# A change to a kernel

A Trainium2 kernel in raw Bass. Each change is traced through the code before it is run; then its result is given, and at the end why.

## The inputs

From the reference program:

~~~python
kernel_name = 'mk_dlrm_tower_d1_rec_r8_09a21f'
~~~

The reference program's inputs, by name, type and shape:

~~~text
dense_ctx: float32 [1024, 16]
ids: int32 [1024, 32]
tbl_0: float32 [1000, 64]
tbl_1: float32 [1000, 64]
tbl_2: float32 [12500, 64]
tbl_3: float32 [1250, 64]
tbl_4: float32 [125000, 64]
tbl_5: float32 [125000, 64]
tbl_6: float32 [1000, 64]
tbl_7: float32 [1250, 64]
tbl_8: float32 [125000, 64]
tbl_9: float32 [1000, 64]
tbl_10: float32 [12500, 64]
tbl_11: float32 [12500, 64]
tbl_12: float32 [1000, 64]
tbl_13: float32 [1250, 64]
tbl_14: float32 [1250, 64]
tbl_15: float32 [1250, 64]
tbl_16: float32 [12500, 64]
tbl_17: float32 [12500, 64]
tbl_18: float32 [1250, 64]
tbl_19: float32 [1000, 64]
tbl_20: float32 [1250, 64]
tbl_21: float32 [12500, 64]
tbl_22: float32 [12500, 64]
tbl_23: float32 [1000, 64]
tbl_24: float32 [1250, 64]
tbl_25: float32 [1250, 64]
tbl_26: float32 [12500, 64]
tbl_27: float32 [1000, 64]
tbl_28: float32 [1000, 64]
tbl_29: float32 [1000, 64]
tbl_30: float32 [1000, 64]
tbl_31: float32 [1000, 64]
W_top1: float32 [512, 512]
b_top1: float32 [512]
W_top2: float32 [512, 256]
b_top2: float32 [256]
W_top3: float32 [256, 1]
L0_rec_W: float32 [496, 64, 64]
~~~

## The kernel

This version passes the check below.

~~~python
from contextlib import ExitStack
import numpy as np
import concourse.bass as bass
from concourse import mybir
ALU = mybir.AluOpType
ACT = mybir.ActivationFunctionType
AX = mybir.AxisListType
F32 = mybir.dt.float32
P = 128
B = 1024
F = 32
D = 64
FP = F // 2
BANK = 512
QB = 256
QT = QB // P
TILES = B // P
UNITS = [(0, 1), (1, 2), (3, 2), (5, 2), (7, 1)]
LAST = len(UNITS) - 1
NPAIR = F * (F - 1) // 2
NCTX = 16
CHUNKS = 4
SUMS = 64
H1, H2 = 512, 256
MLP_SUMS = H1 // P + H2 // P + 1
RING = 3
LAG = 2
TURN = 8
COLUMN_PRODS = 6
ROW_PRODS = 5
FIRST_BATCHES = [2, 1, 1, 1, 1, 1, 1, 2, 2, 2, 2]
LAST_BATCHES = [4, 2, 2, 2, 2, 2, 1, 1]
MLP_STAGES = [("zT", 0), ("layer1", 0), ("layer1", 1), ("layer1", 2), ("layer1", 3), ("layer2", 0), ("layer2", 1), ("layer3", 0)]
MLP_APART = 6
X_WAIT, MLP_WAIT = 8, 24
NARROW, WORK, OWN, SUM, SET, TRANSPOSE, LAYER, SWITCH, RELOAD = 0.69, 0.85, 1.85, 0.2, 0.15, 0.12, 1.72, 0.1, 0.12
MULTIPLY, ROWSUM_DVE, ROWSUM_ACT, ROWSUM_POOL, COPY, RELU, SIGNAL = 1.26, 1.3, 3.9, 4.8, 0.6, 0.47, 0.12
GATHER_FIRST, GATHER, LANDING, W_FIRST, W_PAIR = 3.5, 1.25, 6.0, 6.0, 0.1
ACT_SLACK, DVE_SLACK, MARGIN, NEAR, POOL_AFTER = 0.5, 1.0, 0.6, 0.3, 4
def first_pair(i):
    return sum(F - 1 - a for a in range(i))
def pair(i, j):
    return first_pair(i) + j - i - 1
def w_base(m):
    return sum(F - 2 * a for a in range(m))
W_COLUMNS = w_base(FP)
def row_chunks(m):
    return [] if m > 10 else {3: [12, 8], 2: [12, 7], 1: [12, 8], 0: [12, 7]}.get(m, [12])
def column_groups(m):
    return [k for k in range(m + 1, FP) if not any(c <= k < c + 4 for c in row_chunks(m))]
ROW_UNITS = [(m, c) for m in range(FP - 1, -1, -1) for c in row_chunks(m)]
def tiles(u):
    return UNITS[u][1]
def make_slots():
    slots, single = [], None
    for m in range(FP - 1, -1, -1):
        ks = column_groups(m)
        if m % 8 == 0:
            slots.append(m)
        if len(ks) % 2:
            if single is None:
                single = (m, ks[-1])
            else:
                slots.append((single, (m, ks[-1])))
                single = None
            ks = ks[:-1]
        slots += [((m, k), (m, k + 1)) for k in reversed(ks[::2])]
    return slots
SLOTS = make_slots()
def least_field(x):
    return min(m for m, k in x[2]) if x[0] == "columns" else x[3] if x[0] == "rows" else x[2]
def make_work():
    columns, rows = [], []
    for u in range(len(UNITS)):
        columns += [("own", u, slot) if isinstance(slot, int) else ("columns", u, slot) for slot in SLOTS]
        rows += [("rows", u, t, m, c) for m, c in ROW_UNITS for t in range(tiles(u))]
    return columns, rows
def by_rows(x):
    return x[0] == "rows"
COLUMN_PIECES, ROW_PIECES = [[sum(x[1] < u for x in pieces) for u in range(len(UNITS) + 1)] for pieces in make_work()]
GATHERS = 2 * FP * TILES
AHEAD, APART, LAG = 44, 1.02, 4
FIRST_AHEAD, FIRST_APART = 16, 0.5
W1_BEFORE = [96, 100, 104, 108]
def first_gather(u, m):
    return 2 * FP * UNITS[u][0] + 2 * tiles(u) * (FP - 1 - m)
WITHIN = [sum(x[1] == 0 and least_field(x) >= FP - n for pieces in make_work() for x in pieces) for n in range(FP + 1)]
def pieces_before(g):
    n = int(max((g - AHEAD) * APART, (g - FIRST_AHEAD) * FIRST_APART if g < 2 * FP else 0))
    if g // 2 - LAG <= FP:
        n = min(n, WITHIN[max(0, g // 2 - LAG)])
    return max(0, n)
def z_row(v):
    return 32 * (v % 4) + 2 * (v % SUMS // 4)
def w1_rows():
    index = np.zeros((P, CHUNKS), np.int32)
    for a, slot in enumerate(SLOTS):
        if isinstance(slot, int):
            for g in range(4):
                for r in (0, 1):
                    m = slot + 2 * g + 1 - r
                    index[z_row(2 * a + g // 2) + r, g % 2] = pair(2 * m, 2 * m + 1)
            continue
        for half, (m, k) in enumerate(slot):
            for odd in (0, 1):
                for j in (0, 1):
                    index[z_row(2 * a + odd) + j, half] = pair(2 * m + odd, 2 * k + j)
    of = np.zeros(2 * P, np.int32)
    for n, (m, c) in enumerate(ROW_UNITS):
        for odd in (0, 1):
            for j in range(8):
                of[16 * n + 8 * odd + j] = pair(2 * m + odd, 2 * c + j)
    of[2 * P - NCTX:] = NPAIR + np.arange(NCTX)
    index[:, 2:] = of.reshape(2, P).T
    return index
def make_batches():
    batches = []
    for u in range(len(UNITS)):
        m = FP
        for n in {0: FIRST_BATCHES, LAST: LAST_BATCHES}.get(u, [2] * (FP // 2)):
            batches.append((u, list(range(m - 1, m - 1 - n, -1))))
            m -= n
    return batches
class Order:
    def __init__(self):
        self.columns, self.rows = make_work()
        self.batches = make_batches()
        self.plan, self.work = [], []
        self.pe = self.dve = self.act = self.pool = self.bank = 0.0
        self.fill, self.held, self.x_work = None, False, 0
        self.end, self.gathered = [], []
        self.left = [0.0] * RING
        self.column_work, self.row_work, self.waiting = [], [], []
        self.row_end, self.sum_end, self.z_end = {}, {}, {}
        self.sums = self.batch = 0
        self.x_ready = {}
        self.mlp, self.stage, self.mlp_ready, self.mlp_work = 0, 0, 0.0, -99
        self.w_ready, t = {}, W_FIRST
        for m in range(FP - 1, -1, -1):
            t += (2 * (F - 1 - 2 * m) - 1) * W_PAIR
            self.w_ready[m] = t
    def done(self, u):
        return len(self.column_work) >= COLUMN_PIECES[u + 1] and len(self.row_work) >= ROW_PIECES[u + 1]
    def landed(self, u, m):
        last = first_gather(u, m) + 2 * tiles(u) - 1
        return self.gathered[last] + LANDING if self.gathers_until(last + 1) else None
    def gathers_until(self, end):
        while len(self.gathered) < end:
            g = len(self.gathered)
            begin = self.gathered[-1] if g else GATHER_FIRST
            if g in W1_BEFORE:
                begin += GATHER
            for u in range(2, len(UNITS)):
                if g == first_gather(u, FP - 1):
                    if not self.done(u - 2):
                        return False
                    begin = max(begin, max(e for e, x in zip(self.end, self.work) if x[1] <= u - 2) + SIGNAL)
            n = pieces_before(g)
            if n > len(self.end):
                return False
            if n:
                begin = max(begin, self.end[n - 1] + SIGNAL)
            self.gathered.append(begin + GATHER)
        return True
    def on_pe(self, what, begin, length):
        late = begin > self.pe + 0.01
        self.pe = max(begin, self.pe) + (SWITCH if what != self.fill else RELOAD if late else 0) + length
        self.fill = what
    def on_act(self, length):
        self.act = max(self.act, self.pe + SIGNAL) + length
        return self.act
    def by_act(self, n):
        self.act = max(self.act, self.end[self.row_work[n]] + SIGNAL) + ROWSUM_ACT
        self.row_end[n] = self.act
        self.plan += [("rowsum0", self.row_work[n]), ("rowsum1", self.row_work[n])]
    def by_dve(self, n):
        self.dve = max(self.dve, self.end[self.row_work[n]] + SIGNAL) + ROWSUM_DVE
        self.row_end[n] = self.dve
        self.plan.append(("rowsum", self.row_work[n]))
    def by_pool(self, n):
        self.pool = max(self.pool, self.end[self.row_work[n]] + SIGNAL) + ROWSUM_POOL
        self.row_end[n] = self.pool
        self.plan.append(("poolsum", self.row_work[n]))
    def sum_rows(self, now, limit):
        gathered = self.landed(LAST, 0)
        while self.waiting:
            ready = self.end[self.row_work[self.waiting[0]]] + SIGNAL
            if max(self.act, ready) <= now + ACT_SLACK:
                self.by_act(self.waiting.pop(0))
            elif gathered is not None and max(self.pool, gathered - POOL_AFTER, ready) <= now + ACT_SLACK:
                self.by_pool(self.waiting.pop(0))
            elif max(self.dve, ready) + ROWSUM_DVE <= limit + DVE_SLACK:
                self.by_dve(self.waiting.pop(0))
            else:
                return
    def force_rows(self):
        n = self.waiting.pop(0)
        ready = self.end[self.row_work[n]] + SIGNAL
        (self.by_dve if max(self.dve, ready) + ROWSUM_DVE <= max(self.act, ready) + ROWSUM_ACT else self.by_act)(n)
    def x_candidate(self):
        if self.batch < len(self.batches) and not self.held:
            q, fields = self.batches[self.batch]
            rows = self.landed(q, fields[-1])
            if rows is not None:
                return max(rows, self.bank) + SIGNAL
        return None
    def sum_candidate(self):
        a = self.sums // 2
        if a + TURN // 2 > len(self.column_work) or self.end[self.column_work[a + TURN // 2 - 1]] + SIGNAL > self.pe + NEAR:
            return None
        i = self.sums // SUMS
        if i and self.sums % SUMS == SUMS - TURN and (self.mlp, self.stage) < (i - 1, 5):
            return None
        return max(self.pe, self.z_end[i - 1] + SIGNAL) if self.sums % SUMS == 0 and i else self.pe
    def mlp_candidate(self):
        u = self.mlp
        if u > LAST or u == LAST and self.stage:
            return None
        what, n = MLP_STAGES[self.stage]
        if what == "zT":
            pieces = ROW_PIECES[u + 1]
            if len(self.row_work) < pieces or any(r < pieces for r in self.waiting):
                return None
            ready = max(self.row_end[r] for r in range(pieces))
        elif (what, n) == ("layer1", 0):
            if u not in self.z_end or not self.gathers_until(W1_BEFORE[-1] + 1):
                return None
            ready = max(self.z_end[u], self.mlp_ready, self.gathered[W1_BEFORE[-1]] + LANDING)
        else:
            ready = self.mlp_ready
        if n % 2 == 0 and what != "zT":
            if len(self.work) - self.mlp_work < MLP_APART and len(self.work) < len(self.columns) + len(self.rows):
                return None
            ready = max(ready, self.bank)
        return max(ready + SIGNAL + NEAR, self.pe)
    def column_candidate(self):
        n = len(self.column_work)
        if n == len(self.columns) or n >= COLUMN_PRODS and 2 * (n - COLUMN_PRODS) + 1 not in self.sum_end:
            return None
        kind, q, of = self.columns[n]
        ms = [m for m, k in of] if kind == "columns" else range(of, of + 8)
        if (q, min(ms)) not in self.x_ready:
            return None
        ready = max(self.x_ready[q, min(ms)], self.left[len(self.work) % RING]) + SIGNAL
        return max([self.pe, ready] + [self.w_ready[m] for m in ms])
    def row_candidate(self):
        n = len(self.row_work)
        if n == len(self.rows):
            return None
        q, m = self.rows[n][1], least_field(self.rows[n])
        a = len(self.column_work)
        if (q, m) not in self.x_ready or a < len(self.columns) and q > self.columns[a][1] + 1 \
                or q - 2 > self.mlp or q - 2 == self.mlp and self.stage == 0:
            return None
        ready = max(self.x_ready[q, m], self.left[len(self.work) % RING]) + SIGNAL
        if n >= ROW_PRODS:
            if n - ROW_PRODS not in self.row_end:
                return None
            ready = max(ready, self.row_end[n - ROW_PRODS] - WORK)
        return max(self.pe, ready, self.w_ready[m])
    def take_x(self, begin):
        q, fields = self.batches[self.batch]
        self.on_pe("x", begin, SET + tiles(q) * len(fields) * TRANSPOSE)
        self.plan.append(("x", self.batch))
        self.bank = self.on_act(COPY)
        for m in fields:
            self.x_ready[q, m] = self.bank
        self.batch += 1
    def take_sum(self, begin):
        self.on_pe("sum", begin, TURN * SUM * tiles(self.sums // SUMS) / QT)
        for v in range(self.sums, self.sums + TURN):
            self.plan.append(("sum", v))
            self.sum_end[v] = self.pe
        self.sums += TURN
        if self.sums % SUMS == 0:
            self.z_end[self.sums // SUMS - 1] = self.on_act(COPY)
    def take_mlp(self, begin):
        what, n = MLP_STAGES[self.stage]
        layer = LAYER * tiles(self.mlp) / QT
        self.on_pe("x", begin, {"zT": SET + 4 * TRANSPOSE, "layer3": layer / 2}.get(what, layer))
        self.plan.append((what, self.mlp if what == "zT" else (self.mlp, n)))
        self.held = what not in ("zT", "layer3") and n % 2 == 0
        if not self.held:
            self.bank = self.mlp_ready = self.on_act(COPY if what in ("zT", "layer3") else 2 * RELU)
            self.mlp_work = len(self.work)
        else:
            self.mlp_ready = self.pe
        self.stage += 1
        if self.stage == len(MLP_STAGES):
            self.mlp, self.stage = self.mlp + 1, 0
    def take_work(self, x, begin):
        share = 1 if by_rows(x) else tiles(x[1]) / QT
        length = (OWN if x[0] == "own" else WORK) * share
        self.on_pe(x[0] == "own", begin, length)
        self.sum_rows(max(begin, self.pe - length), self.pe + SIGNAL)
        w, n = len(self.work), len(self.row_work)
        begin = max(self.dve, self.pe + SIGNAL)
        if by_rows(x) and n >= ROW_PRODS:
            begin = max(begin, self.row_end[n - ROW_PRODS])
        self.dve = begin + (2 if x[0] == "own" else 1) * (MULTIPLY if share == 1 else NARROW)
        self.work.append(x)
        self.end.append(self.dve)
        self.left[w % RING] = self.dve
        self.plan.append(("work", w))
        if by_rows(x):
            self.waiting.append(n)
            self.row_work.append(w)
        else:
            self.column_work.append(w)
    def place(self, x, taken, until):
        u = x[1]
        return u + (taken - until[u]) / (until[u + 1] - until[u])
    def next(self):
        found = {"x": self.x_candidate(), "sum": self.sum_candidate(), "mlp": self.mlp_candidate(),
                 "row": self.row_candidate(), "column": self.column_candidate()}
        found = {what: begin for what, begin in found.items() if begin is not None}
        if not found:
            if self.waiting:
                self.force_rows()
                return True
            return False
        delay = {what: begin + (MARGIN if what == "x" else 0) for what, begin in found.items()}
        soon = max(self.pe + NEAR / 2, min(delay.values()) + NEAR / 6)
        found = {what: begin for what, begin in found.items() if delay[what] <= soon}
        work = "row" in found or "column" in found
        if work and self.fill not in ("sum", "x"):
            if len(self.work) - self.x_work < X_WAIT and self.batch > len(FIRST_BATCHES):
                found.pop("x", None)
            if len(self.work) - self.mlp_work < MLP_WAIT:
                found.pop("mlp", None)
        if "x" in found:
            self.take_x(found["x"])
            self.x_work = len(self.work)
        elif "sum" in found:
            self.take_sum(found["sum"])
        elif "mlp" in found:
            self.take_mlp(found["mlp"])
        else:
            a, n = len(self.column_work), len(self.row_work)
            if "row" in found and ("column" not in found or self.place(self.rows[n], n, ROW_PIECES)
                                   <= self.place(self.columns[a], a, COLUMN_PIECES)):
                self.take_work(self.rows[n], found["row"])
            else:
                self.take_work(self.columns[a], found["column"])
        return True
def make_plan():
    order = Order()
    while order.next():
        pass
    plan = order.plan
    assert len(order.work) == COLUMN_PIECES[-1] + ROW_PIECES[-1]
    if ("zT", LAST) not in plan:
        plan.append(("zT", LAST))
    plan += [("layer1", (LAST, n)) for n in range(4)] + [("layer2", (LAST, n)) for n in range(2)] + [("layer3", (LAST, 0))]
    for n in (0, 1):
        first = next(w for w, x in enumerate(order.work) if x[0] == "own" and x[2] == 8 - 8 * n)
        plan.insert(plan.index(("work", first - 3)), ("wT", n))
    return plan, order.work, order.batches
def dlrm_tower(nc, dense_ctx, ids, tables, W, W1, b1, W2, b2, W3, w1_index, out):
    plan, work, batches = make_plan()
    ctx = ExitStack()
    with ctx:
        def sb(name, shape, dt=F32):
            return ctx.enter_context(nc.sbuf_tensor(name, shape, dt))
        def sem(name):
            return ctx.enter_context(nc.semaphore(name))
        ids_sb = sb("ids_sb", [P, TILES, F], mybir.dt.int32)
        w1_index_sb = sb("w1_index_sb", [P, CHUNKS], mybir.dt.int32)
        rows = sb("rows", [P, 2 * QT, F * D])
        w_sb = sb("w_sb", [P, W_COLUMNS, D])
        X = sb("X", [P, 2 * FP, QB])
        column_products = sb("column_products", [P, COLUMN_PRODS, 2, BANK])
        row_products = sb("row_products", [P, ROW_PRODS, 2, BANK])
        ident = sb("ident", [P, P])
        ones_window = sb("ones_window", [P, 62])
        z_nat = sb("z_nat", [P, 2 * QT, 2 * P])
        z = sb("z", [P, CHUNKS, QB])
        h1 = sb("h1", [P, H1 // P, QB])
        h2 = sb("h2", [P, H2 // P, QB])
        y = sb("y", [1, QB])
        w1_sb = sb("w1_sb", [P, CHUNKS, H1])
        w2_sb = sb("w2_sb", [P, H1 // P, H2])
        w3_sb = sb("w3_sb", [P, H2 // P])
        b1_sb = sb("b1_sb", [P, H1 // P])
        b2_sb = sb("b2_sb", [P, H2 // P])
        left = ctx.enter_context(nc.psum_tensor("left", [P, RING, 2, BANK], F32))
        turned = ctx.enter_context(nc.psum_tensor("turned", [P, BANK], F32))
        z_sum = ctx.enter_context(nc.psum_tensor("z_sum", [P, BANK], F32))
        ids_loaded = sem("ids_loaded")
        index_loaded = sem("index_loaded")
        context_loaded = [sem(f"context_loaded{b}") for b in (0, 1)]
        w1_loaded = sem("w1_loaded")
        mlp_loaded = sem("mlp_loaded")
        w_loaded = [sem(f"w_loaded{m}") for m in range(FP)]
        rows_gathered = [[sem(f"rows_gathered{b}_{m}") for m in range(FP)] for b in (0, 1)]
        ident_zeroed = sem("ident_zeroed")
        ident_ready = sem("ident_ready")
        window_ready = sem("window_ready")
        transposed = sem("transposed")
        copied = sem("copied")
        projected = sem("projected")
        multiplied = sem("multiplied")
        dve_summed = sem("dve_summed")
        act_summed = sem("act_summed")
        pool_summed = sem("pool_summed")
        halved = sem("halved")
        summed = sem("summed")
        z_copied = sem("z_copied")
        layer_summed = sem("layer_summed")
        layer_copied = sem("layer_copied")
        y_stored = sem("y_stored")
        slot, freed = {}, []
        turn, turn_freed = {}, []
        copies = {}
        for what, n in plan:
            if what == "work":
                slot[what, n] = len(freed)
                freed.append((multiplied, n + 1))
            elif what in ("x", "zT", "wT"):
                turn[what, n] = len(turn_freed)
                copies[what, n] = len(copies) + 1
                turn_freed.append((copied, len(copies)))
            elif what in ("layer1", "layer2") and n[0] == LAST and n[1] % 2 == 0:
                slot[what, n[1]] = len(freed)
                freed.append((layer_copied, MLP_SUMS * LAST + {"layer1": n[1] + 2, "layer2": 6}[what]))
            elif what in ("layer1", "layer2") and n[1] % 2 == 0 or what == "layer3":
                turn[what, n] = len(turn_freed)
                turn_freed.append((layer_copied, MLP_SUMS * n[0] + {"layer1": n[1] + 2, "layer2": 6, "layer3": 7}[what]))
        def claim(eng, n):
            if n >= RING:
                eng.wait_ge(*freed[n - RING])
            return n % RING
        def claim_turned(eng, n):
            if n:
                eng.wait_ge(*turn_freed[n - 1])
        x_ready = {(q, m): copies["x", n] for n, (q, fields) in enumerate(batches) for m in fields}
        columns_before, rows_before = [], []
        for x in work:
            n = len(columns_before)
            columns_before.append(sum(not by_rows(a) for a in work[:n]))
            rows_before.append(sum(by_rows(a) for a in work[:n]))
        row_work = [w for w, x in enumerate(work) if by_rows(x)]
        dve_sums = [n for what, n in plan if what == "rowsum"]
        act_sums = [n for what, n in plan if what == "rowsum1"]
        pool_sums = [n for what, n in plan if what == "poolsum"]
        work_of_unit = [max(w + 1 for w, x in enumerate(work) if x[1] <= u) for u in range(len(UNITS))]
        def wait_row_sums(eng, n):
            last = row_work[n - 1]
            for by, pieces in ((dve_summed, dve_sums), (act_summed, act_sums), (pool_summed, pool_sums)):
                done = sum(w <= last for w in pieces)
                if done:
                    eng.wait_ge(by, done)
        def z_nat_free(eng, q):
            if q >= 2:
                eng.wait_ge(transposed, copies["zT", q - 2])
        rows_until = [16 * 2 * sum(tiles(v) for v in range(u % 2, u + 1, 2)) for u in range(len(UNITS))]
        def columns_of(u):
            return P * tiles(u)
        block = ctx.enter_context(nc.Block())
        @block.sync
        def _(sp):
            sp.dma_start(ids_sb[:, :, :], ids.rearrange("(t p) f -> p t f", p=P)).then_inc(ids_loaded, 16)
            for m in range(FP - 1, -1, -1):
                for i in (2 * m, 2 * m + 1):
                    if i < F - 1:
                        a, pairs, odd = first_pair(i), F - 1 - i, i % 2
                        column = w_base(m) + 1 + odd
                        sp.dma_start(w_sb[D * odd:D * odd + D, column:column + pairs, :],
                                     W[a:a + pairs].rearrange("p d e -> d p e")).then_inc(w_loaded[m], 16)
                if m == FP // 2:
                    sp.dma_start(w1_index_sb[:, :], w1_index).then_inc(index_loaded, 16)
            def load_context(u):
                first, n = UNITS[u]
                slot = 2 * (u % 2)
                sp.dma_start(z_nat[:, slot:slot + n, 2 * P - NCTX:],
                             dense_ctx[P * first:P * (first + n), :].rearrange("(t p) f -> p t f", p=P)).then_inc(context_loaded[u % 2], 16)
            load_context(0)
            load_context(1)
            sp.dma_start(w2_sb[:, :, :], W2.rearrange("(c p) n -> p c n", p=P)).then_inc(mlp_loaded, 16)
            with nc.allow_non_contiguous_dma(reason="a few hundred words"):
                sp.dma_start(w3_sb[:, :], W3.rearrange("(c p) n -> p (c n)", p=P)).then_inc(mlp_loaded, 16)
                sp.dma_start(b1_sb[:, :], b1.rearrange("(c p) -> p c", p=P)).then_inc(mlp_loaded, 16)
                sp.dma_start(b2_sb[:, :], b2.rearrange("(c p) -> p c", p=P)).then_inc(mlp_loaded, 16)
            for u, (first, n) in enumerate(UNITS):
                sp.wait_ge(layer_copied, MLP_SUMS * (u + 1))
                sp.dma_start(out[P * first:P * (first + n), :].rearrange("b o -> o b"), y[:, 0:P * n]).then_inc(y_stored, 16)
                if u + 2 <= LAST:
                    load_context(u + 2)
            sp.wait_ge(y_stored, 16 * len(UNITS))
        @block.gpsimd
        def _(pool):
            nc.gpsimd.memset(ident[:, :], 0.0).then_inc(ident_zeroed, 1)
            pool.wait_ge(ident_zeroed, 1)
            nc.gpsimd.affine_select(out=ident[:, :], in_=ident[:, :], compare_op=ALU.not_equal, fill=1.0, base=0,
                                    pattern=[[-1, P]], channel_multiplier=1).then_inc(ident_ready, 1)
            pool.wait_ge(ids_loaded, 16)
            for u, (first, tiles_of_u) in enumerate(UNITS):
                if u >= 2:
                    pool.wait_ge(multiplied, work_of_unit[u - 2])
                for m in range(FP - 1, -1, -1):
                    for n in range(2 * tiles_of_u):
                        t, f, g = n // 2, 2 * m + n % 2, first_gather(u, m) + n
                        if g in W1_BEFORE:
                            c = W1_BEFORE.index(g)
                            if c == 0:
                                pool.wait_ge(index_loaded, 16)
                            pool.indirect_dma_start(
                                out=w1_sb[:, c, :], out_offset=None, in_=W1,
                                in_offset=bass.IndirectOffsetOnAxis(ap=w1_index_sb[:, c:c + 1], axis=0),
                            ).then_inc(w1_loaded, 16)
                        before = pieces_before(g)
                        if before:
                            pool.wait_ge(multiplied, before)
                        pool.indirect_dma_start(
                            out=rows[:, u % 2 * QT + t, f * D:(f + 1) * D], out_offset=None, in_=tables[f],
                            in_offset=bass.IndirectOffsetOnAxis(ap=ids_sb[:, first + t, f:f + 1], axis=0),
                        ).then_inc(rows_gathered[u % 2][m], 16)
            halvings = 0
            for what, w in plan:
                if what == "poolsum":
                    x, n = work[w], rows_before[w]
                    pool.wait_ge(multiplied, w + 1)
                    z_nat_free(pool, x[1])
                    column = 16 * ROW_UNITS.index(x[3:5])
                    of = row_products[:, n % ROW_PRODS, :, :].rearrange("p o (j d) -> p (o j) d", d=D)
                    d = D // 2
                    while d:
                        to = of[:, :, 0:d] if d > 1 else z_nat[:, x[1] % 2 * QT + x[2], column:column + 16].unsqueeze(2)
                        ins = nc.gpsimd.tensor_tensor(to, of[:, :, 0:d], of[:, :, d:2 * d], ALU.add)
                        if d > 1:
                            halvings += 1
                            ins.then_inc(halved, 1)
                            pool.wait_ge(halved, halvings)
                        d //= 2
                    ins.then_inc(pool_summed, 1)
        @block.vector
        def _(dve):
            nc.vector.memset(ones_window[:, :], 0.0).then_inc(window_ready, 1)
            dve.wait_ge(window_ready, 1)
            nc.vector.memset(ones_window[0:D, 30:31], 1.0).then_inc(window_ready, 1)
            nc.vector.memset(ones_window[D:P, 31:32], 1.0).then_inc(window_ready, 1)
            def multiply(w):
                dve.wait_ge(projected, w + 1)
                x, s = work[w], slot["work", w] % RING
                q = x[1]
                if not by_rows(x):
                    a, c = columns_before[w], columns_of(q)
                    to, of = [bank[:, :, 0:2 * c].rearrange("p o (g b) -> p o g b", b=c)
                              for bank in (column_products[:, a % COLUMN_PRODS, :, :], left[:, s, :, :])]
                    if a >= COLUMN_PRODS:
                        dve.wait_ge(summed, 2 * (a - COLUMN_PRODS + 1))
                    if x[0] == "own":
                        for r in (0, 1):
                            part, n = slice(D * r, D * r + D), q % 2 * FP + x[2] + 1 - r
                            ins = nc.vector.tensor_tensor(to[part], of[part],
                                                          X[part, n:n + 7:2, 0:c].rearrange("p (o g) b -> p o g b", o=2), ALU.mult)
                        ins.then_inc(multiplied, 1)
                        return
                    (m, k), (m2, k2) = x[2]
                    n = q % 2 * FP + k
                    fields = X[:, n:n + 1 + (k2 != k), 0:c].unsqueeze(1).to_broadcast([P, 2, 2, c])
                    nc.vector.tensor_tensor(to, of, fields, ALU.mult).then_inc(multiplied, 1)
                    return
                n = rows_before[w]
                if n >= ROW_PRODS:
                    wait_row_sums(dve, n - ROW_PRODS + 1)
                t, c = q % 2 * QT + x[2], x[4]
                nc.vector.tensor_tensor(row_products[:, n % ROW_PRODS, :, :], left[:, s, :, :],
                                        rows[:, t:t + 1, 2 * D * c:2 * D * (c + 4)].to_broadcast([P, 2, BANK]),
                                        ALU.mult).then_inc(multiplied, 1)
            def row_sum(w):
                x, n = work[w], rows_before[w]
                dve.wait_ge(multiplied, w + 1)
                z_nat_free(dve, x[1])
                column = 16 * ROW_UNITS.index(x[3:5])
                nc.vector.tensor_reduce(z_nat[:, x[1] % 2 * QT + x[2], column:column + 16],
                                        row_products[:, n % ROW_PRODS, :, :].rearrange("p o (j d) -> p (o j) d", d=D),
                                        AX.X, ALU.add).then_inc(dve_summed, 1)
            for what, n in plan:
                if what == "work":
                    multiply(n)
                elif what == "rowsum":
                    row_sum(n)
        @block.scalar
        def _(act):
            def copy_x(n):
                q, fields = batches[n]
                act.wait_ge(transposed, copies["x", n])
                if q >= 2:
                    act.wait_ge(multiplied, work_of_unit[q - 2])
                a, b = q % 2 * FP + fields[-1], q % 2 * FP + fields[0] + 1
                c = columns_of(q)
                ins = nc.scalar.activation(X[:, a:b, 0:c], turned[:, 0:c * (b - a)].rearrange("p (k b) -> p k b", b=c), ACT.Copy)
                ins.then_inc(copied, 1)
            def copy_wT(n):
                act.wait_ge(transposed, copies["wT", n])
                for i, m in enumerate(range(15 - 8 * n, 7 - 8 * n, -2)):
                    ins = nc.scalar.activation(w_sb[D:P, w_base(m) + 1, :], turned[0:D, D * i:D * (i + 1)], ACT.Copy)
                ins.then_inc(copied, 1)
            def row_sum(w, o):
                x, n = work[w], rows_before[w]
                act.wait_ge(multiplied, w + 1)
                z_nat_free(act, x[1])
                for j in range(8):
                    tile, column = x[1] % 2 * QT + x[2], 16 * ROW_UNITS.index(x[3:5]) + 8 * o + j
                    product = row_products[:, n % ROW_PRODS, o, j * D:(j + 1) * D]
                    ins = nc.scalar.activation(product, product, ACT.Copy, accum_out=z_nat[:, tile, column:column + 1])
                if o:
                    ins.then_inc(act_summed, 1)
            def z_free(q):
                if q:
                    act.wait_ge(layer_summed, MLP_SUMS * (q - 1) + H1 // P)
            def copy_z_sum(q):
                act.wait_ge(summed, SUMS * (q + 1))
                z_free(q)
                c = columns_of(q)
                nc.scalar.activation(z[:, 0:2, 0:c], z_sum[:, 0:2 * c].rearrange("p (c b) -> p c b", b=c),
                                     ACT.Copy).then_inc(z_copied, 1)
            def copy_zT(q):
                act.wait_ge(transposed, copies["zT", q])
                z_free(q)
                c = columns_of(q)
                nc.scalar.activation(z[:, 2:4, 0:c], turned[:, 0:2 * c].rearrange("p (c b) -> p c b", b=c),
                                     ACT.Copy).then_inc(copied, 1)
            def relu(what, q, n):
                act.wait_ge(mlp_loaded, 64)
                c = columns_of(q)
                bank = left[:, slot[what, n // 2 * 2] % RING, n % 2, 0:c] if q == LAST else turned[:, n % 2 * c:n % 2 * c + c]
                to, bias, sums = (h1, b1_sb, n + 1) if what == "layer1" else (h2, b2_sb, H1 // P + n + 1)
                if q < LAST:
                    sums += 1 - n % 2
                act.wait_ge(layer_summed, MLP_SUMS * q + sums)
                nc.scalar.activation(to[:, n, 0:c], bank, ACT.Relu, bias=bias[:, n:n + 1]).then_inc(layer_copied, 1)
            for what, n in plan:
                if what == "x":
                    copy_x(n)
                elif what == "wT":
                    copy_wT(n)
                elif what in ("rowsum0", "rowsum1"):
                    row_sum(n, what == "rowsum1")
                elif what == "sum" and n % SUMS == SUMS - 1:
                    copy_z_sum(n // SUMS)
                elif what == "zT":
                    copy_zT(n)
                elif what in ("layer1", "layer2") and n[1] % 2:
                    relu(what, n[0], n[1] - 1)
                    relu(what, *n)
                elif what == "layer3":
                    act.wait_ge(layer_summed, MLP_SUMS * (n[0] + 1))
                    if n[0]:
                        act.wait_ge(y_stored, 16 * n[0])
                    c = columns_of(n[0])
                    nc.scalar.activation(y[:, 0:c], turned[0:1, 0:c], ACT.Copy).then_inc(layer_copied, 1)
        @block.tensor
        def _(pe):
            def transpose_x(n):
                q, fields = batches[n]
                if n == 0:
                    pe.wait_ge(ident_ready, 1)
                for m in fields:
                    pe.wait_ge(rows_gathered[q % 2][m], rows_until[q])
                claim_turned(pe, turn["x", n])
                for m in fields:
                    for t in range(tiles(q)):
                        column = columns_of(q) * (m - fields[-1]) + P * t
                        ins = nc.tensor.transpose(turned[:, column:column + P],
                                                  rows[:, q % 2 * QT + t, 2 * D * m:2 * D * (m + 1)], ident[:, :])
                ins.then_inc(transposed, 1)
            def transpose_w(n):
                claim_turned(pe, turn["wT", n])
                for i, m in enumerate(range(15 - 8 * n, 7 - 8 * n, -2)):
                    pe.wait_ge(w_loaded[m], 32 if m < FP - 1 else 16)
                    ins = nc.tensor.transpose(turned[0:D, D * i:D * (i + 1)], w_sb[0:D, w_base(m) + 1, :], ident[0:D, 0:D])
                ins.then_inc(transposed, 1)
            def transpose_z(q):
                pe.wait_ge(context_loaded[q % 2], 16 * (q // 2 + 1))
                wait_row_sums(pe, ROW_PIECES[q + 1])
                claim_turned(pe, turn["zT", q])
                for c in (0, 1):
                    for t in range(tiles(q)):
                        column = columns_of(q) * c + P * t
                        ins = nc.tensor.transpose(turned[:, column:column + P], z_nat[:, q % 2 * QT + t, P * c:P * c + P], ident[:, :])
                ins.then_inc(transposed, 1)
            def weights(odd, m, k, n):
                column = w_base(m) + 2 * (k - m)
                return w_sb[D * odd:D * odd + D, column:column + n, :].rearrange("p a e -> p (a e)")
            def project(w):
                x = work[w]
                q, s = x[1], claim(pe, slot["work", w])
                pe.wait_ge(copied, x_ready[q, least_field(x)])
                if q == 0:
                    for m in [m for m, k in x[2]] if x[0] == "columns" else [x[3]] if x[0] == "rows" else range(x[2], x[2] + 8):
                        pe.wait_ge(w_loaded[m], 32 if m < FP - 1 else 16)
                width = columns_of(q)
                if x[0] == "columns":
                    for g, (m, k) in enumerate(x[2]):
                        for odd in (0, 1):
                            ins = nc.tensor.matmul(left[:, s, odd, width * g:width * (g + 1)], weights(odd, m, k, 2),
                                                   X[D * odd:D * odd + D, q % 2 * FP + m, 0:width], start=True, stop=True)
                elif x[0] == "rows":
                    t, m, c = x[2:]
                    for odd in (0, 1):
                        ins = nc.tensor.matmul(left[:, s, odd, :], X[D * odd:D * odd + D, q % 2 * FP + m, P * t:P * (t + 1)],
                                               weights(odd, m, c, 8), start=True, stop=True)
                else:
                    pe.wait_ge(copied, copies["wT", 1 - x[2] // 8])
                    for g in range(4):
                        for o in (0, 1):
                            m, part, to = x[2] + 2 * g + o, slice(D * o, D * o + D), slice(D - D * o, P - D * o)
                            ins = nc.tensor.matmul(left[to, s, g // 2, g % 2 * width:(g % 2 + 1) * width], w_sb[part, w_base(m) + 1, :],
                                                   X[part, q % 2 * FP + m, 0:width], start=True, stop=True)
                ins.then_inc(projected, 1)
            def reduce(v):
                w = column_work[v // 2]
                if v == 0:
                    pe.wait_ge(window_ready, 3)
                pe.wait_ge(multiplied, w + 1)
                if v % SUMS == 0 and v:
                    pe.wait_ge(z_copied, v // SUMS)
                r, t, width = v % 4, v % SUMS // 4, columns_of(v // SUMS)
                nc.tensor.matmul(z_sum[32 * r:32 * r + 32, 0:2 * width], ones_window[:, 30 - 2 * t:62 - 2 * t],
                                 column_products[:, v // 2 % COLUMN_PRODS, v % 2, 0:2 * width],
                                 start=(t == 0), stop=(t == SUMS // 4 - 1)).then_inc(summed, 1)
            def layer1(q, n):
                pe.wait_ge(w1_loaded, 16 * CHUNKS)
                pe.wait_ge(copied, copies["zT", q])
                pe.wait_ge(z_copied, q + 1)
                width = columns_of(q)
                if q == LAST:
                    use = slot["layer1", n // 2 * 2]
                    bank = left[:, claim(pe, use) if n % 2 == 0 else use % RING, n % 2, 0:width]
                else:
                    if n % 2 == 0:
                        claim_turned(pe, turn["layer1", (q, n)])
                    bank = turned[:, n % 2 * width:n % 2 * width + width]
                for c in (2, 3, 0, 1):
                    ins = nc.tensor.matmul(bank, w1_sb[:, c, n * P:(n + 1) * P], z[:, c, 0:width], start=(c == 2), stop=(c == 1))
                ins.then_inc(layer_summed, 1)
            def layer2(q, n):
                if n and q == LAST:
                    return
                halves = (0, 1) if q == LAST else (n,)
                width = columns_of(q)
                pe.wait_ge(mlp_loaded, 64)
                if q == LAST:
                    s = claim(pe, slot["layer2", 0])
                    banks = [left[:, s, half, 0:width] for half in (0, 1)]
                else:
                    if n == 0:
                        claim_turned(pe, turn["layer2", (q, n)])
                    banks = [turned[:, half * width:(half + 1) * width] for half in (0, 1)]
                for c in range(H1 // P):
                    if n == 0:
                        pe.wait_ge(layer_copied, MLP_SUMS * q + c + 1)
                    for half in halves:
                        ins = nc.tensor.matmul(banks[half], w2_sb[:, c, half * P:(half + 1) * P],
                                               h1[:, c, 0:width], start=(c == 0), stop=(c == H1 // P - 1))
                        if c == H1 // P - 1:
                            ins.then_inc(layer_summed, 1)
            def layer3(q):
                claim_turned(pe, turn["layer3", (q, 0)])
                width = columns_of(q)
                for c in range(H2 // P):
                    pe.wait_ge(layer_copied, MLP_SUMS * q + H1 // P + c + 1)
                    ins = nc.tensor.matmul(turned[0:1, 0:width], w3_sb[:, c:c + 1], h2[:, c, 0:width],
                                           start=(c == 0), stop=(c == H2 // P - 1))
                ins.then_inc(layer_summed, 1)
            column_work = [w for w, x in enumerate(work) if not by_rows(x)]
            for what, n in plan:
                if what == "x":
                    transpose_x(n)
                elif what == "work":
                    project(n)
                elif what == "sum":
                    reduce(n)
                elif what == "zT":
                    transpose_z(n)
                elif what == "wT":
                    transpose_w(n)
                elif what == "layer1":
                    layer1(*n)
                elif what == "layer2":
                    layer2(*n)
                elif what == "layer3":
                    layer3(n[0])
def kernel(**inputs):
    import concourse.bacc as _bacc
    from concourse.bass_utils import run_bass_kernel_spmd as _run
    nc = _bacc.Bacc("TRN2", target_bir_lowering=False, num_devices=1)
    arrays = {}
    def given(name, a):
        a = np.ascontiguousarray(a)
        arrays[f"in_{name}_dram"] = a
        return nc.dram_tensor(f"in_{name}_dram", a.shape, mybir.dt.from_np(a.dtype), kind="ExternalInput").ap()
    tables = [given(f"tbl_{f}", inputs[f"tbl_{f}"]) for f in range(F)]
    args = [given(n, inputs[n]) for n in ("L0_rec_W", "W_top1", "b_top1", "W_top2", "b_top2", "W_top3")]
    ctx_and_ids = [given(n, inputs[n]) for n in ("dense_ctx", "ids")]
    index = given("w1_rows", w1_rows())
    out = nc.dram_tensor("out_0_dram", (B, 1), F32, kind="ExternalOutput").ap()
    dlrm_tower(nc, *ctx_and_ids, tables, *args, index, out)
    r = _run(nc, [arrays], core_ids=[0])
    return r.results[0]["out_0_dram"]
~~~

## The check

Each version is built for the chip and then run in the instruction-level simulator with its race detector on. The run must end, and the outputs must be finite and agree with the reference within bounds. A version can fail by a data race, a semaphore race, a deadlock, NaN or inf, wrong values, a read of memory that it has not written, or a refusal by the build. The simulator fills memory that was never written with NaN and refuses most reads of bytes that still belong to an earlier tile.

## Change 1, to the kernel above

~~~diff
--- before.py
+++ after.py
@@ -33,6 +33,7 @@
 MLP_STAGES = [("zT", 0), ("layer1", 0), ("layer1", 1), ("layer1", 2), ("layer1", 3), ("layer2", 0), ("layer2", 1), ("layer3", 0)]
 MLP_APART = 6
 X_WAIT, MLP_WAIT = 8, 24
+LEAD = 0.1
 NARROW, WORK, OWN, SUM, SET, TRANSPOSE, LAYER, SWITCH, RELOAD = 0.69, 0.85, 1.85, 0.2, 0.15, 0.12, 1.72, 0.1, 0.12
 MULTIPLY, ROWSUM_DVE, ROWSUM_ACT, ROWSUM_POOL, COPY, RELU, SIGNAL = 1.26, 1.3, 3.9, 4.8, 0.6, 0.47, 0.12
 GATHER_FIRST, GATHER, LANDING, W_FIRST, W_PAIR = 3.5, 1.25, 6.0, 6.0, 0.1
@@ -338,7 +339,7 @@
         else:
             a, n = len(self.column_work), len(self.row_work)
             if "row" in found and ("column" not in found or self.place(self.rows[n], n, ROW_PIECES)
-                                   <= self.place(self.columns[a], a, COLUMN_PIECES)):
+                                   <= self.place(self.columns[a], a, COLUMN_PIECES) + (LEAD if self.rows[n][1] == LAST else 0)):
                 self.take_work(self.rows[n], found["row"])
             else:
                 self.take_work(self.columns[a], found["column"])
@@ -349,8 +350,12 @@
         pass
     plan = order.plan
     assert len(order.work) == COLUMN_PIECES[-1] + ROW_PIECES[-1]
+    end = plan.index(("work", len(order.work) - 1))
+    sums = [x for x in plan[end:] if x[0] == "sum"] + [("sum", v) for v in range(order.sums, SUMS * len(UNITS))]
+    plan = [x for x in plan if x not in sums]
     if ("zT", LAST) not in plan:
         plan.append(("zT", LAST))
+    plan += [("early", n) for n in range(4)] + sums
     plan += [("layer1", (LAST, n)) for n in range(4)] + [("layer2", (LAST, n)) for n in range(2)] + [("layer3", (LAST, 0))]
     for n in (0, 1):
         first = next(w for w, x in enumerate(order.work) if x[0] == "own" and x[2] == 8 - 8 * n)
@@ -387,6 +392,7 @@
         turned = ctx.enter_context(nc.psum_tensor("turned", [P, BANK], F32))
         z_sum = ctx.enter_context(nc.psum_tensor("z_sum", [P, BANK], F32))
         ids_loaded = sem("ids_loaded")
+        more_ids_loaded = sem("more_ids_loaded")
         index_loaded = sem("index_loaded")
         context_loaded = [sem(f"context_loaded{b}") for b in (0, 1)]
         w1_loaded = sem("w1_loaded")
@@ -420,10 +426,13 @@
                 turn[what, n] = len(turn_freed)
                 copies[what, n] = len(copies) + 1
                 turn_freed.append((copied, len(copies)))
-            elif what in ("layer1", "layer2") and n[0] == LAST and n[1] % 2 == 0:
-                slot[what, n[1]] = len(freed)
-                freed.append((layer_copied, MLP_SUMS * LAST + {"layer1": n[1] + 2, "layer2": 6}[what]))
-            elif what in ("layer1", "layer2") and n[1] % 2 == 0 or what == "layer3":
+            elif what == "early" and n % 2 == 0:
+                slot["layer1", n] = len(freed)
+                freed.append((layer_copied, MLP_SUMS * LAST + n + 2))
+            elif what == "layer2" and n == (LAST, 0):
+                slot["layer2", 0] = len(freed)
+                freed.append((layer_copied, MLP_SUMS * LAST + 6))
+            elif what in ("layer1", "layer2") and n[0] < LAST and n[1] % 2 == 0 or what == "layer3":
                 turn[what, n] = len(turn_freed)
                 turn_freed.append((layer_copied, MLP_SUMS * n[0] + {"layer1": n[1] + 2, "layer2": 6, "layer3": 7}[what]))
         def claim(eng, n):
@@ -459,7 +468,9 @@
         block = ctx.enter_context(nc.Block())
         @block.sync
         def _(sp):
-            sp.dma_start(ids_sb[:, :, :], ids.rearrange("(t p) f -> p t f", p=P)).then_inc(ids_loaded, 16)
+            by_tile = ids.rearrange("(t p) f -> p t f", p=P)
+            n = tiles(0)
+            sp.dma_start(ids_sb[:, 0:n, :], by_tile[:, 0:n, :]).then_inc(ids_loaded, 16)
             for m in range(FP - 1, -1, -1):
                 for i in (2 * m, 2 * m + 1):
                     if i < F - 1:
@@ -467,6 +478,8 @@
                         column = w_base(m) + 1 + odd
                         sp.dma_start(w_sb[D * odd:D * odd + D, column:column + pairs, :],
                                      W[a:a + pairs].rearrange("p d e -> d p e")).then_inc(w_loaded[m], 16)
+                if m == FP - 2:
+                    sp.dma_start(ids_sb[:, n:, :], by_tile[:, n:, :]).then_inc(more_ids_loaded, 16)
                 if m == FP // 2:
                     sp.dma_start(w1_index_sb[:, :], w1_index).then_inc(index_loaded, 16)
             def load_context(u):
@@ -495,6 +508,8 @@
                                     pattern=[[-1, P]], channel_multiplier=1).then_inc(ident_ready, 1)
             pool.wait_ge(ids_loaded, 16)
             for u, (first, tiles_of_u) in enumerate(UNITS):
+                if u == 1:
+                    pool.wait_ge(more_ids_loaded, 16)
                 if u >= 2:
                     pool.wait_ge(multiplied, work_of_unit[u - 2])
                 for m in range(FP - 1, -1, -1):
@@ -721,21 +736,25 @@
                 nc.tensor.matmul(z_sum[32 * r:32 * r + 32, 0:2 * width], ones_window[:, 30 - 2 * t:62 - 2 * t],
                                  column_products[:, v // 2 % COLUMN_PRODS, v % 2, 0:2 * width],
                                  start=(t == 0), stop=(t == SUMS // 4 - 1)).then_inc(summed, 1)
-            def layer1(q, n):
+            def layer1(q, n, chunks, begins, ends):
                 pe.wait_ge(w1_loaded, 16 * CHUNKS)
-                pe.wait_ge(copied, copies["zT", q])
-                pe.wait_ge(z_copied, q + 1)
+                if 2 in chunks:
+                    pe.wait_ge(copied, copies["zT", q])
+                if 0 in chunks:
+                    pe.wait_ge(z_copied, q + 1)
                 width = columns_of(q)
                 if q == LAST:
                     use = slot["layer1", n // 2 * 2]
-                    bank = left[:, claim(pe, use) if n % 2 == 0 else use % RING, n % 2, 0:width]
+                    bank = left[:, claim(pe, use) if begins and n % 2 == 0 else use % RING, n % 2, 0:width]
                 else:
                     if n % 2 == 0:
                         claim_turned(pe, turn["layer1", (q, n)])
                     bank = turned[:, n % 2 * width:n % 2 * width + width]
-                for c in (2, 3, 0, 1):
-                    ins = nc.tensor.matmul(bank, w1_sb[:, c, n * P:(n + 1) * P], z[:, c, 0:width], start=(c == 2), stop=(c == 1))
-                ins.then_inc(layer_summed, 1)
+                for c in chunks:
+                    ins = nc.tensor.matmul(bank, w1_sb[:, c, n * P:(n + 1) * P], z[:, c, 0:width],
+                                           start=(begins and c == chunks[0]), stop=(ends and c == chunks[-1]))
+                if ends:
+                    ins.then_inc(layer_summed, 1)
             def layer2(q, n):
                 if n and q == LAST:
                     return
@@ -777,8 +796,10 @@
                     transpose_z(n)
                 elif what == "wT":
                     transpose_w(n)
+                elif what == "early":
+                    layer1(LAST, n, [2, 3], True, False)
                 elif what == "layer1":
-                    layer1(*n)
+                    layer1(*n, *(([0, 1], False, True) if n[0] == LAST else ([2, 3, 0, 1], True, True)))
                 elif what == "layer2":
                     layer2(*n)
                 elif what == "layer3":
~~~

### Trace

1. The hunks in order.
   - `LEAD = 0.1`: a new constant.
   - `next`: rows of unit LAST (4) may run 0.1 of a unit ahead of columns. This alters the order of `work`, and so the `left` slots.
   - `make_plan`: "sum" entries from the last work onward, plus any never planned, move behind zT(LAST) and four new ("early", n) entries.
   - New semaphore `more_ids_loaded`.
   - Slot table: `slot["layer1", 0]` and `slot["layer1", 2]` are given at "early"; `slot["layer2", 0]` at layer2 (LAST, 0).
   - Sync: `ids_sb` is loaded in two DMAs. Pool: a wait on the second at `u == 1`.
   - `layer1`: chunk list and begin/end flags; for LAST it is split into chunks [2, 3], then [0, 1]. PE dispatch for "early".

2. LEAD. A LAST row is taken if its place is at most the column place + 0.1. The first has place 4.0, so it may start once columns reach about 3.9. Could this read or overwrite live data of unit 2, which shares parity 0? `copy_x` for q=4 waits `multiplied >= work_of_unit[2]`, computed from the actual work list as the largest index of units 0 to 2. The gathers of unit 4 wait the same value before writing `rows`. Row sums into `z_nat` wait through `z_nat_free` on the transpose of zT(2), and `row_candidate` refuses a LAST row until mlp has passed zT of unit 2. All of these follow the new order.

3. Can the new order deadlock? A row needs `row_end[n - 5]` known, so the sum that frees its product is already in the plan. A column needs `2 * (n - 6) + 1 in sum_end`, so the PE has issued the sums that free its product. Pool waits `pieces_before(g)`, and `gathers_until` returns False when that many pieces are not yet planned, so no x batch is planned ahead of its gathers. A "poolsum" needs `landed(LAST, 0)`, so the pieces that the gathers wait for precede it in the plan; on the Pool queue the loop of gathers stands before the loop that issues any "poolsum". Row sums pop `waiting` in FIFO order, so the counts in `wait_row_sums` (`w <= last`) still match each engine's order. Every wait points backwards in the plan. A planner stuck before all work is placed would trip the assert on the work count; no cycle creating that follows from LEAD, since `column` and `row` remain alternatives and only the preference moves.

4. Which sums move? There are 32 slots a unit (SUMS 64, two sums per piece), so 160 columns. The last, n=159, needs sum 307 in `sum_end`; sums come eight at a time, so 0 to 311 are planned before it. At most 312 to 319 can lie at or after `end`, and if the last work is a row, possibly none. `order.sums` up to 320 fills in any unplanned ones in ascending order, without duplicates, because entries already in the plan are below `order.sums`.

5. Does anything left before the moved sums need them? The last DVE multiply of a column waits `summed >= 2 * (159 - 6 + 1) = 308`, met by sums 0 to 307. Unit 3's layer1 waits `z_copied >= 4`, produced after sum 255. zT(LAST) waits row sums, context and `turned`; its copy waits `z_free(4)`, that is `layer_summed >= 7*3 + 4 = 25`, all four layer1 groups of unit 3. The mlp order puts these before zT(LAST). None needs sum 312 or later. On ACT, copy_zT(4) comes before copy_z_sum(4), and copy_zT does not wait on `summed`. No cycle.

6. Is unit 3 complete in the plan before the tail? `mlp_candidate` goes on until LAST with stage 1; MLP_APART is waived once all work is placed, and `force_rows` empties `waiting`. Missing sums no longer matter, since the new list adds them.

7. Slot numbering. With N pieces of work, all precede "early" in the plan; hence layer1 0 is index N, layer1 2 is N+1, layer2 is N+2. Claims:
   - early 0: `freed[N-3]`, multiplied N-2
   - early 2: `freed[N-2]`, multiplied N-1
   - layer2: `freed[N-1]`, multiplied N

   Early 1 and 3 use `use % RING` with no claim, the second bank of a slot already claimed. The later `layer1` has begins False, so no second claim. Freed entries of these indices are never waited on, as nothing claims N+3.

8. Name lookups. `relu` for LAST reads `slot["layer1", 0]`, `slot["layer1", 2]` and `slot["layer2", 0]`: all defined. In the table loop, ("early", 1) falls through: `what == "layer2"` is false, and the last test short-circuits before `n[0]`. ("layer1", (4, n)) and ("layer2", (4, 1)) get no turn; layer3 does. DVE, ACT and Pool loops ignore "early".

9. Accumulation split in two. Could another start clear a group left open? Early n opens a group in bank (s, n % 2): four different banks over slots N and N+1, each 512 fp32 = 2 KiB. Chunk 2 has start True, chunk 3 False. In between the PE writes only `z_sum`, a bank of its own. The Trainium skill's PSUM page says `first_mm` clears bits over its own 2 KiB bank and the written quadrants only. So the open groups survive; chunk 0 then has start False and adds, and chunk 1 has stop. The sum of 2, 3, 0, 1 is the same as before.

10. Is a partial read possible? `layer_summed` is raised only `if ends`, so early raises nothing. The final groups raise 29, 30, 31, 32; relu n waits 28 + n + 1. ACT relus are placed at the layer1 entries, after copy_z_sum(4). A PE write beside a DVE read of the same bank is excluded by the claims of step 7, since each waits for the multiply that last read that slot.

11. Reads of `z`. Early has `2 in chunks` and waits `copied >= copies["zT", LAST]`, after which z[:, 2:4] holds unit 4. The second half has `0 in chunks` and waits `z_copied >= 5`, covering z[:, 0:2]. ACT's later write of z[:, 0:2] does not overlap early's reads, and it waits `z_free(4)`, so unit 3's readers are done. `w1_loaded >= 64` is still waited on in both calls. For earlier units the call passes [2, 3, 0, 1], True, True: the old behaviour exactly.

12. Moved sums on the PE. `reduce(312)` to `reduce(319)` wait `multiplied` for pieces 156 to 159 of the columns. t is 14 or 15 and stop falls at t=15, as before; nothing else writes `z_sum` in between. Copy 4 waits `summed >= 320`.

13. The ids split. tiles(0) is 1, so DMA one fills tile 0 and DMA two tiles 1 to 7; the regions are disjoint. Unit 0 gathers read `first + t = 0`. Units 1 on read tiles 1 to 7, after `more_ids_loaded >= 16`. The two DMAs have their own semaphores, so neither count can be filled by the other, as the DMA page of the Trainium skill requires. In Sync, `n` stays 1 until m == 14; the loop binds only m, i, a, pairs, odd and column, and `load_context` has its own n. The W1 gathers at g=96 are in unit 2 and use `index_loaded`. One more semaphore keeps the total below the 256 on the core, of which some are reserved.

14. wT insertion still finds ("work", first - 3), which lies in unit 0, untouched by the moved tail. `turned` order: layer3 of LAST claims after the preceding turn, zT(LAST), is copied.

15. Weighing. No fault was met. The riskiest new access is the resumed accumulation into `left` after intervening sums; it closes on `start=(begins and c == chunks[0])` with four separate banks, and on `if ends` for the signal. The remaining doubt is a planner order, changed by LEAD, that cannot be unrolled fully by hand. The forecast is that the version passes.

Verdict before the run: it passes the check (chance of passing: 90 in 100).

### Result

The version passed the check.

## Why change 1 passed

A near version failed with a semaphore race:

~~~text
SemaphoreRace: SP (I-56) increments semaphore 100:ids_loaded from 16 to 32 and is not ordered after Pool (I-115)'s wait for it >= 16, which can be met by SP (I-52) (incremented it to 16) and also by this update: on hardware the wait may pass after either.
~~~

From that version to this one:

~~~diff
--- before.py
+++ after.py
@@ -352,5 +352,5 @@
     assert len(order.work) == COLUMN_PIECES[-1] + ROW_PIECES[-1]
     end = plan.index(("work", len(order.work) - 1))
-    sums = [x for x in plan[end:] if x[0] == "sum"]
+    sums = [x for x in plan[end:] if x[0] == "sum"] + [("sum", v) for v in range(order.sums, SUMS * len(UNITS))]
     plan = [x for x in plan if x not in sums]
     if ("zT", LAST) not in plan:
@@ -393,4 +393,5 @@
         z_sum = ctx.enter_context(nc.psum_tensor("z_sum", [P, BANK], F32))
         ids_loaded = sem("ids_loaded")
+        more_ids_loaded = sem("more_ids_loaded")
         index_loaded = sem("index_loaded")
         context_loaded = [sem(f"context_loaded{b}") for b in (0, 1)]
@@ -479,5 +480,5 @@
                                      W[a:a + pairs].rearrange("p d e -> d p e")).then_inc(w_loaded[m], 16)
                 if m == FP - 2:
-                    sp.dma_start(ids_sb[:, n:, :], by_tile[:, n:, :]).then_inc(ids_loaded, 16)
+                    sp.dma_start(ids_sb[:, n:, :], by_tile[:, n:, :]).then_inc(more_ids_loaded, 16)
                 if m == FP // 2:
                     sp.dma_start(w1_index_sb[:, :], w1_index).then_inc(index_loaded, 16)
@@ -509,5 +510,5 @@
             for u, (first, tiles_of_u) in enumerate(UNITS):
                 if u == 1:
-                    pool.wait_ge(ids_loaded, 32)
+                    pool.wait_ge(more_ids_loaded, 16)
                 if u >= 2:
                     pool.wait_ge(multiplied, work_of_unit[u - 2])
~~~

The easiest place to break is the split `ids` load. `ids_loaded` now counts only the tile-0 DMA and `more_ids_loaded` only the DMA for tiles 1 to 7, so each `wait_ge(..., 16)` has one possible source. Unit 0 gathers read tile 0; `if u == 1: pool.wait_ge(more_ids_loaded, 16)` precedes every read of tiles 1 to 7.

The near version let both DMAs increment `ids_loaded`, with Pool waiting for 16 and then 32. The message names SP I-56 taking it from 16 to 32, unordered after Pool I-115's wait for 16, which I-52 was meant to meet. The code agrees: three `W` DMAs (one at m=15, two at m=14) lie between I-52 and I-56.

The deciding rule comes from the message, and the Trainium skill's DMA page supports it: increments from two DMAs in flight on one semaphore can fill the count before the first has landed.

The other new risk, the split layer-1 accumulation, holds by `start=(begins and c == chunks[0])`: four groups lie in four banks of `left`, the PE writes only `z_sum` in between, and `if ends` keeps `layer_summed` back until the sum is complete.

On a chip. No chip run of this version is shown, and a pass in the simulator leaves that open.

The trace in hindsight. The forecast was right. Step 13 decided it: it checked that the two DMAs have separate semaphores, the point where the near version failed; step 9 closed the split accumulation. Recounted: 160 columns, last needing sum 307; 312 to 319 movable; claims on N-2, N-1 and N; `layer_summed` 25, then 29 to 32. Step 5's order, copy_zT(4) before copy_z_sum(4), was not shown for a plan whose last work is a row, but neither copy needs it. Step 3's planner order was argued, not unrolled; the run settles that doubt for this plan in the simulator.

To carry over. When one DMA is split in two so that a first consumer can start early, check that each part has its own semaphore, or that the second part's increment is ordered after the first part's increment or after the wait for it, and that every later reader waits on the part that holds its bytes.
